# A change to a kernel

A Trainium2 kernel in raw Bass for eight cores. Each change is traced through the code before it is run; then its result is given, and at the end why.

## The inputs

From the reference program:

~~~python
kernel_name = 'mk_macaron_d1_jaxref_1024_57edb3'
def setup_inputs(seed: int = 0):
    np.random.seed(seed)
    _w = jnp.asarray
    def _L0_attn_setup():
        import jax, jax.numpy as jnp
        import numpy as np
        MAX_DIST = 8
        GUIDANCE_WEIGHT = 0.4
        EPS_MAG = 1e-06
        EPS_COS = 1e-08
        EPS_WSUM = 1e-08
        key = jax.random.key(seed)
        k1, k2 = jax.random.split(key)
        embeddings = jax.random.normal(k1, (4, 2048, 1024), dtype=jnp.float32)
        guidance_trajectories = jax.random.normal(k2, (512, 1024), dtype=jnp.float32)
        return {'embeddings': embeddings, 'guidance_trajectories': guidance_trajectories}
    _L0_attn_in = _L0_attn_setup()
    def _L0_ffn_setup():
        import jax, jax.numpy as jnp
        import numpy as np
        EPS = 1e-08
        def _ternary_linear(x, w):
            alpha = jnp.mean(jnp.abs(w))
            w_t = jnp.sign(w) * (jnp.abs(w) > 0.5 * alpha).astype(w.dtype)
            w_q = w + jax.lax.stop_gradient(w_t - w)
            d = x.shape[-1]
            rms = jnp.sqrt(jnp.sum(x * x, axis=-1, keepdims=True)) / jnp.sqrt(jnp.asarray(d, x.dtype))
            x_norm = x / (rms + EPS)
            return jnp.einsum('bsd,fd->bsf', x_norm, w_q)
        key = jax.random.key(seed)
        k1, k2, k3 = jax.random.split(key, 3)
        d_model, d_ff = (1024, 4096)
        B, S = (4, 4096)
        x = jax.random.normal(k1, (B, S, d_model), dtype=jnp.float32)
        w_up = jax.random.normal(k2, (d_ff, d_model), dtype=jnp.float32) * 0.02
        w_down = jax.random.normal(k3, (d_model, d_ff), dtype=jnp.float32) * 0.02
        return {'x': x, 'w_up': w_up, 'w_down': w_down}
    _L0_ffn_in = _L0_ffn_setup()
    _d = {
        "L0_attn_embeddings": _L0_attn_in["embeddings"],
        "L0_attn_guidance_trajectories": _L0_attn_in["guidance_trajectories"],
        "L0_ffn_w_up": _L0_ffn_in["w_up"],
        "L0_ffn_w_down": _L0_ffn_in["w_down"],
    }
    _x0 = _d["L0_attn_embeddings"]
    _d["L0_attn_embeddings"] = jax.random.normal(jax.random.fold_in(jax.random.key(seed), 1), (8, 4096, 1024), dtype=_x0.dtype)
    del _x0
    return _d
~~~

## The kernel

This version passes the check below. Parts that the changes do not touch are left out, as marked.

~~~python
import numpy as np
import concourse.bass as bass
import concourse.mybir as mybir
from concourse.bass_utils import run_bass_kernel_spmd
F32 = mybir.dt.float32
BF16 = mybir.dt.bfloat16
FP8 = mybir.dt.float8e4
AF = mybir.ActivationFunctionType
ALU = mybir.AluOpType
AX = mybir.AxisListType
S, D, G, F = 4096, 1024, 512, 4096
NCORE = 8
B = 256
DT, FT, GT = D // 128, F // 128, G // 128
NP = FT // 2
NQ = DT // 2
def wait(e, sem, value):
    if value > 0:
        e.wait_ge(sem, value)
def build(T=S):
    NB = T // B
    nc = bass.Bass("TRN2", target_bir_lowering=False)
    x_hbm = nc.dram_tensor("xT", [D, T], F32, kind="ExternalInput").ap()
    out_hbm = nc.dram_tensor("out", [D, T], F32, kind="ExternalOutput").ap()
# ... lines 25 to 29 left out
    out_blk = out_hbm.rearrange("(t p) n -> p t n", p=128)
# ... lines 31 to 33 left out
    offs = {}
    def sb(name, cols, dtype, at=None):
        nbytes = cols * mybir.dt.size(dtype)
        if at is None:
            off[0] = (off[0] + 31) // 32 * 32
            at = off[0]
            off[0] += nbytes
        offs[name] = at
        return nc.alloc_sbuf_tensor_at(name, [128, cols], dtype, offset=base + at).ap()
    def tiles(ap, n):
        return ap.rearrange("p (t n) -> p t n", t=n)
    w8u = tiles(sb("w8u", DT * F, FP8), DT)
    w8d = tiles(sb("w8d", FT * D, FP8), DT)
    gsTf = sb("gsT", DT * G, F32)
    gsT = tiles(gsTf, DT)
    gd = tiles(sb("gd", GT * D, F32), GT)
    xn_h = sb("xn_h", DT * B, BF16)
    xn_l = sb("xn_l", DT * B, BF16)
    g_h = tiles(sb("g_h", FT * B, BF16), FT)
    g_l = tiles(sb("g_l", FT * B, BF16), FT)
    X = [sb(f"X{i}", DT * B, F32) for i in range(2)]
    cb = sb("cb", DT * B, F32)
    sq = sb("sq", DT * B, F32)
    dl = sb("dl", DT * B, F32)
    QTf = sb("QT", GT * B, F32, at=offs["dl"])
    QT = tiles(QTf, GT)
    YW = B + 8
    lnf = sb("ln", DT * YW, F32)
    ln = tiles(lnf, DT)
# ... lines 63 to 69 stand in the diff
    sB = sb("sB", B, F32)
    g32 = [sb(f"g32_{i}", 2 * B, F32) for i in range(2)]
    fA = sb("fA", B, F32)
    fB = sb("fB", B, F32)
    sS = sb("sS", B, F32)
    mg = sb("mg", B, F32)
    t2w = sb("t2w", YW, F32)
# ... lines 77 to 85 left out
    lnc = sb("lnc", DT, F32)
    yc = sb("yc", DT * 7, F32)
# ... lines 88 to 92 left out
    thr = sb("thr", 4, F32)
    cols = {n: sb(n, 2, F32) for n in ("mgc", "t2c", "imc", "anc", "rc", "mx", "nb", "sm", "be")}
    assert off[0] <= ARENA, f"SBUF over budget: {off[0]}"
    UP_AT = [offs["gsT"], offs["g_h"], offs["g_l"], offs["gd"], offs["X0"], offs["sq"],
             offs["w8d"], offs["w8d"] + 16384]
    assert offs["X1"] == offs["X0"] + 8192 and offs["dl"] == offs["sq"] + 8192
# ... lines 99 to 105 stand in the diff
    bank = [nc.alloc_psum_tensor(f"bank{i}", [128, 512], F32).ap() for i in range(8)]
    M, O, ST, SIM, IB = bank[0:2], bank[2:4], bank[4], bank[5:7], bank[7]
    NC = 135
    def inf(b, q):
        return (SIM[0], SIM[1], IB, SIM[0])[q] if b == 0 else (IB, SIM[0], SIM[1], IB)[q]
    FIRST = 29
    def sem(name):
        return nc.alloc_semaphore(name)
    s_const, s_band = sem("constants_made"), sem("bands_masked")
    s_wu = [sem(f"wup_piece_{i}") for i in range(8)]
    s_wd = [sem(f"wdn_piece_{i}") for i in range(8)]
    s_wr = {i: sem(f"wdn_piece_again_{i}") for i in range(4, 8)}
    s_guid, s_guidT = sem("guid_loaded"), sem("guidT_loaded")
    s_cb, s_res = sem("x_loaded_for_norm"), [sem(f"x_loaded_residual_{i}") for i in range(2)]
# ... lines 120 to 125 stand in the diff
                                           sem("guid_norm_root"), sem("guid_inverse"), sem("guid_scaled"))
    s_mm1, s_mm2, s_ssq = sem("first_matmul_pair"), sem("second_matmul_pair"), sem("gelu_square_sums")
    s_gelu, s_gsqr, s_rt = sem("gelu_pair"), sem("gelu_squared_pair"), sem("gelu_rms_root")
    s_hi, s_lo, s_acc = sem("gelu_high_pair"), sem("gelu_low_pair"), sem("gelu_square_added")
    s_sc, s_evm, s_x = sem("out_scale_steps"), sem("out_scaled_pair"), sem("residual_added_pair")
    s_xn, s_xh, s_xl = sem("rows_normalised"), sem("rows_high"), sem("rows_low")
    s_t1, s_m1, s_c1, s_q1, s_u1, s_v1, s_r1, s_a1 = (
        sem("n1_row_tree"), sem("n1_mean_pe"), sem("n1_centred"), sem("n1_squared"), sem("n1_square_tree"),
        sem("n1_var_pe"), sem("n1_roots"), sem("n1_scale_steps"))
    s_t2, s_m2, s_c2, s_q2, s_u2, s_v2, s_r2, s_a2 = (
        sem("n2_row_tree"), sem("n2_mean_pe"), sem("n2_centred"), sem("n2_squared"), sem("n2_square_tree"),
        sem("n2_var_pe"), sem("n2_roots"), sem("n2_scale_steps"))
    s_ta, s_ma, s_ca, s_qa, s_ua, s_va, s_ra, s_aa = (
        sem("na_row_tree"), sem("na_mean_pe"), sem("na_centred"), sem("na_squared"), sem("na_square_tree"),
        sem("na_var_pe"), sem("na_root"), sem("na_scale"))
    s_ln, s_lnc, s_dl, s_dq, s_ud, s_mag = (sem("ln_rows"), sem("ln_carried"), sem("steps_taken"),
                                           sem("steps_squared"), sem("step_square_tree"), sem("magnitudes_pe"))
    s_mr, s_th2 = sem("magnitude_roots"), sem("magnitude_tanh")
    s_tk = sem("tanh_carried")
    s_al, s_cc, s_y, s_yc, s_u, s_iw = (sem("alpha_steps"), sem("column_steps"), sem("weighted_steps"),
                                        sem("weighted_carried"), sem("window_sums"), sem("weight_sums"))
    s_sim, s_mx, s_nb, s_exp, s_rs, s_be, s_bd = (sem("sims_tile"), sem("sims_max"), sem("sims_bias"), sem("exp_tile"),
                                                  sem("exp_inverse"), sem("beta"), sem("band_scaled"))
    s_qt, s_qe, s_qf, s_inf, s_ie, s_iv = (sem("q_tile"), sem("q_evacuated"), sem("q_carried"), sem("influence_pair"),
                                          sem("influence_steps"), sem("attention_added"))
    def f1(b):
        return 0 if b == 0 else 2 * b - 1
    def f2(b):
        return 2 * b + 2 if b < NB - 1 else 2 * NB - 1
# ... lines 155 to 158 left out
    def sync_prog(e):
        def rows(w, g):
            return w[g * 128:(g + 1) * 128, :]
        e.dma_start(out=tiles(cb, DT), in_=x_blk[:, :, 0:B]).then_inc(s_cb, 16)
        for g in range(8):
            e.dma_start(out=up[g], in_=rows(wup_hbm, g)).then_inc(s_wu[g], 16)
        e.wait_ge(s_xl, 1)
        e.dma_start(out=tiles(cb, DT), in_=x_blk[:, :, B:2 * B]).then_inc(s_cb, 16)
        for n, g in enumerate(SUMS):
            if g >= 4:
                e.wait_ge(s_tu, UNDER[g - 4] + 1)
            else:
                e.wait_ge(s_absd, 2 * SUMS.index(g + 4) + 2)
            e.dma_start(out=dn[g % 4], in_=rows(wdn_hbm, g)).then_inc(s_wd[g], 16)
        for g in (4, 5):
            e.wait_ge(s_td, g - 3)
            e.dma_start(out=dn[g - 4], in_=rows(wdn_hbm, g)).then_inc(s_wr[g], 16)
        e.wait_ge(s_td, 3)
        e.dma_start(out=tiles(X[0], DT), in_=x_blk[:, :, 0:B]).then_inc(s_res[0], 16)
        for g in (6, 7):
            e.wait_ge(s_td, g - 1)
            e.dma_start(out=dn[g - 6], in_=rows(wdn_hbm, g)).then_inc(s_wr[g], 16)
        e.wait_ge(s_td, 7)
        e.dma_start(out=gsT, in_=guidT_hbm.rearrange("(t p) g -> p t g", p=128)).then_inc(s_guidT, 16)
        e.wait_ge(s_td, 8)
        e.wait_ge(s_gs, 2)
        e.dma_start(out=gd, in_=guid_hbm.rearrange("(t p) d -> p t d", p=128)).then_inc(s_guid, 16)
        for i in range(0, NB):
            if i + 1 < NB:
                b = i + 1
                if b >= 2:
                    e.wait_ge(s_out[b % 2], 16 * (b // 2))
                e.dma_start(out=tiles(X[b % 2], DT),
                            in_=x_blk[:, :, b * B:(b + 1) * B]).then_inc(s_res[b % 2], 16)
            if i + 2 < NB:
                b = i + 2
# ... lines 195 to 204 stand in the diff
        e.memset(tiny, 1e-30).then_inc(s_const, 1)
        e.iota(bandC, pattern=[[-1, 128]], base=7, channel_multiplier=1,
               allow_small_or_imprecise_dtypes=True).then_inc(s_const, 1)
        e.iota(bandP, pattern=[[-1, 8]], base=-121, channel_multiplier=1,
               allow_small_or_imprecise_dtypes=True).then_inc(s_const, 1)
        e.iota(j8, pattern=[[0, 8]], base=-1, channel_multiplier=1,
# ... lines 211 to 231 left out
    def vector_prog(e):
# ... lines 233 to 253 left out
        e.tensor_copy(band0[:, 0:8], j8).then_inc(s_ramp, 1)
        def threshold(k, n):
            lo, hi = (0, NU) if k == 0 else (64, 64 + ND)
            e.tensor_reduce(thr[:, 0:1], wsum[:, lo:hi], AX.X, ALU.add).then_inc(s_th, 1)
            e.wait_ge(s_thp, k + 1)
            e.tensor_scalar_mul(thr[:, 1:2], ST[:, 0:1], 0.5 * D / float(F * D)).then_inc(s_th, 1)
# ... lines 260 to 291 stand in the diff
            e.wait_ge(s_wu[g], 16)
            e.tensor_reduce(wsum[:, UP_SUM[g]:UP_SUM[g] + n], tiles(up[g][:, 0:512 * n], n), AX.X, ALU.add,
                            apply_absolute_value=True).then_inc(s_abs, 1)
        def tree(dst, src, done, n):
            e.tensor_add(dst[:, 0:4 * B], src[:, 0:4 * B], src[:, 4 * B:8 * B]).then_inc(done, 1)
            e.wait_ge(done, n + 1)
            e.tensor_add(dst[:, 0:2 * B], dst[:, 0:2 * B], dst[:, 2 * B:4 * B]).then_inc(done, 1)
            e.wait_ge(done, n + 2)
            e.tensor_add(dst[:, 0:B], dst[:, 0:B], dst[:, B:2 * B]).then_inc(done, 1)
        def scale_rows(c, scale, s_scale, v):
            e.wait_ge(s_scale, v)
            e.tensor_mul(tiles(c, DT), tiles(c, DT), wide(scale, DT)).then_inc(s_xn, 1)
        def split_rows(f, c):
            e.wait_ge(s_xn, f + 1)
            wait(e, s_mm1, 16 * f)
            if f == 1:
                e.wait_ge(s_td, 8)
# ... lines 309 to 316 left out
        def ffn_low(f, p):
            k = 16 * f + p
            g = g32[p % 2]
            e.wait_ge(s_gelu, k + 1)
            gh = g_h[:, 2 * p:2 * p + 2, :]
            gl = g_l[:, 2 * p:2 * p + 2, :]
            e.wait_ge(s_hi, k + 1)
            e.tensor_sub(gl, pairs(g), gh).then_inc(s_lo, 1)
        def ffn_add(f, p):
            k = 16 * f + p
            g = g32[p % 2]
            e.wait_ge(s_gsqr, k + 1)
            if p == 0:
                wait(e, s_ssq, f)
                e.tensor_copy(acc, g).then_inc(s_acc, 1)
            else:
                e.wait_ge(s_acc, k)
                e.tensor_add(acc, acc, g).then_inc(s_acc, 1)
        def ffn_pair(f, p):
            ffn_low(f, p)
            ffn_add(f, p)
        def ffn_scale(f):
            e.wait_ge(s_rt, f + 1)
            wait(e, s_x, 4 * f)
# ... lines 341 to 343 left out
        def ffn_out(f, q, x, res):
# ... lines 345 to 353 left out
            e.tensor_add(xs, o, xs).then_inc(s_x, 1)
        def n1_mean(b):
            e.wait_ge(s_cb, 16 * (b + 1))
            if b >= 2:
                e.wait_ge(s_u, 8 * (b - 1))
            if b == 2:
                e.wait_ge(s_ie, FIRST)
            wait(e, s_v1, b)
            if b == 1:
                e.wait_ge(s_tu, 4)
            tree(lnf, cb, s_t1, 3 * b)
        def n1_centre(b):
            e.wait_ge(s_m1, b + 1)
            m = (SIM[0] if b >= 2 else ST)[:, 0:B]
            e.tensor_sub(tiles(cb, DT), tiles(cb, DT), wide(m, DT)).then_inc(s_c1, 1)
        def n1_var(b):
            e.wait_ge(s_q1, b + 1)
            tree(lnf, lnf, s_u1, 3 * b)
        def n1_scale(b):
            rms_scale(fA, fB, s_r1, s_a1, 2 * b)
            scale_rows(cb, fA, s_a1, 2 * b + 2)
        def n1_rows(b):
            split_rows(f1(b), cb)
        def n2_mean(b):
            e.wait_ge(s_iv, 4 * b + 4)
            tree(sq, X[b % 2], s_t2, 3 * b)
        def n2_centre(b):
            e.wait_ge(s_m2, b + 1)
            e.wait_ge(s_inf, 4 * b + 4)
            e.tensor_sub(tiles(dl, DT), tiles(X[b % 2], DT), wide(ST[:, 0:B], DT)).then_inc(s_c2, 1)
# ... lines 384 to 386 left out
        def n2_rows(b):
            rms_scale(sA, sB, s_r2, s_a2, 2 * b)
            scale_rows(dl, sA, s_a2, 2 * b + 2)
            split_rows(f2(b), dl)
        def na_mean(b):
            e.wait_ge(s_x, 4 * f1(b) + 4)
            wait(e, s_v2, b)
            tree(sq, X[b % 2], s_ta, 3 * b)
        def na_centre(b):
            e.wait_ge(s_ma, b + 1)
            e.wait_ge(s_v1, min(b + 2, NB))
            e.tensor_sub(ln[:, :, 1:B + 1], tiles(X[b % 2], DT), wide(ST[:, 0:B], DT)).then_inc(s_ca, 1)
# ... lines 399 to 404 left out
        def na_rows(b):
            e.wait_ge(s_aa, b + 1)
            e.tensor_mul(ln[:, :, 1:B + 1], ln[:, :, 1:B + 1], wide(sB, DT)).then_inc(s_ln, 1)
        def na_steps(b):
            e.wait_ge(s_ln, b + 1)
            before = lnc.unsqueeze(2) if b else ln[:, :, 1:2]
            e.tensor_copy(ln[:, :, 0:1], before).then_inc(s_lnc, 1)
            e.wait_ge(s_lnc, 2 * b + 1)
            e.tensor_copy(lnc.unsqueeze(2), ln[:, :, B:B + 1]).then_inc(s_lnc, 1)
            e.tensor_sub(tiles(dl, DT), ln[:, :, 1:B + 1], ln[:, :, 0:B]).then_inc(s_dl, 1)
# ... lines 415 to 417 left out
        def at_alpha(b):
# ... lines 419 to 424 left out
            e.scalar_tensor_tensor(al, mg, 1e-6, al, ALU.is_gt, ALU.mult).then_inc(s_al, 1)
        def at_columns(b):
# ... lines 427 to 438 left out
            e.scalar_tensor_tensor(c["rc"], c["mgc"], 1e-6, c["rc"], ALU.is_gt, ALU.mult).then_inc(s_cc, 1)
        def at_max(b, k):
            t = 2 * b + k
            e.wait_ge(s_sim, t + 1)
            e.reduce_max(cols["mx"][:, k:k + 1], SIM[k], AX.X).then_inc(s_mx, 1)
# ... lines 444 to 447 left out
        def at_beta(b, k):
            t = 2 * b + k
            sl = slice(k, k + 1)
            e.wait_ge(s_exp, t + 1)
            e.reciprocal(cols["sm"][:, sl], cols["sm"][:, sl]).then_inc(s_rs, 1)
            e.wait_ge(s_rs, t + 1)
            e.scalar_tensor_tensor(cols["be"][:, sl], cols["t2c"][:, sl], 0.4, cols["sm"][:, sl],
# ... lines 455 to 458 left out
            e.tensor_scalar(bs[k], band0 if t == 0 else band, cols["be"][:, sl], None, ALU.mult).then_inc(s_bd, 1)
        def at_weighted(b):
            y = ln
            e.wait_ge(s_al, 3 * b + 3)
            e.tensor_mul(y[:, :, 7:B + 7], tiles(dl, DT), wide(al, DT)).then_inc(s_y, 1)
            if b:
                e.wait_ge(s_yc, 2 * b)
                e.tensor_copy(y[:, :, 0:7], tiles(yc, DT)).then_inc(s_yc, 1)
# ... lines 467 to 473 left out
            e.tensor_copy(tiles(yc, DT), y[:, :, B:B + 7]).then_inc(s_yc, 1)
        W = [0.1 + 0.9 * k / 7.0 for k in range(8)]
        def at_window(b, ks):
            y, u = ln, tiles(sq, DT)
            for k in ks:
                src = y[:, :, k:k + B]
                if k == 0:
                    e.wait_ge(s_yc, 2 * b + 2)
                    e.wait_ge(s_mag, b + 1)
                    e.tensor_scalar(u, src, 0.6 * W[0], None, ALU.mult).then_inc(s_u, 1)
                else:
                    e.wait_ge(s_u, 8 * b + k)
                    e.scalar_tensor_tensor(u, src, 0.6 * W[k], u, ALU.mult, ALU.add).then_inc(s_u, 1)
        def at_first_window():
            y, u = ln, tiles(sq, DT)
# ... lines 489 to 500 left out
        def at_weights(b):
# ... lines 502 to 505 left out
            for k in range(8):
                src = t2w[:, k:k + B]
                if k == 0:
                    e.wait_ge(s_yc, 2 * b + 2)
                    wait(e, s_iv, 4 * b)
                    e.tensor_scalar(iw, src, W[0], None, ALU.mult).then_inc(s_iw, 1)
                else:
                    e.wait_ge(s_iw, n)
                    e.scalar_tensor_tensor(iw, src, W[k], iw, ALU.mult, ALU.add).then_inc(s_iw, 1)
# ... lines 515 to 532 left out
        def q_carry(b):
            e.wait_ge(s_qe, 2 * b + 2)
            near = [tiles(SIM[k][:, 0:3 * NC], 3)[:, :, 128:135] for k in range(2)]
            last = [ST[:, k * NC + 128:k * NC + 135] for k in range(2)]
            if b:
                e.wait_ge(s_qf, 3 * b)
                e.tensor_add(QT[:, :, 0:7], QT[:, :, 0:7], tiles(qc, GT)).then_inc(s_qf, 1)
# ... lines 540 to 544 left out
            e.tensor_copy(tiles(qc, GT)[:, 0:3, :], near[1])
            e.tensor_copy(qc[:, 21:28], last[1]).then_inc(s_qf, 1)
        def at_out(b, q):
            n = FIRST + 8 * b + 2 * q
            sl = slice(2 * q * B, (2 * q + 2) * B)
# ... lines 550 to 554 left out
            e.tensor_add(sq[:, sl], inf(b, q), sq[:, sl]).then_inc(s_ie, 1)
            e.wait_ge(s_ie, n + 1)
            e.tensor_mul(tiles(sq[:, sl], 2), tiles(sq[:, sl], 2), wide(iw, 2)).then_inc(s_ie, 1)
            e.wait_ge(s_ie, n + 2)
            e.tensor_add(X[b % 2][:, sl], X[b % 2][:, sl], sq[:, sl]).then_inc(s_iv, 1)
# ... lines 560 to 575 left out
        n1_mean(0)
        abs_sum(0)
        n1_centre(0)
        abs_sum(1)
        n1_var(0)
        n1_scale(0)
        n1_rows(0)
        for g in (3, 4, 6, 7):
            abs_sum(g)
# ... lines 585 to 623 stand in the diff
        for p in range(NP):
            ffn_low(1, p)
            if p == 0:
                na_centre(0)
            if p == 1:
                guidance_inverse()
# ... lines 630 to 649 left out
            if p == 13:
                at_weighted(0)
                at_beta(0, 0)
                at_beta(0, 1)
            if p == 14:
                at_window(0, (0, 1))
# ... lines 656 to 666 stand in the diff
        at_out(0, 1)
        at_out(0, 2)
        ffn_out(1, 1, X[1], None)
        at_out(0, 3)
        n2_mean(0)
        n1_mean(2)
        n2_centre(0)
        n2_var(0)
        ffn_out(1, 2, X[1], None)
        n1_centre(2)
# ... lines 677 to 683 stand in the diff
            if 0 < i < NB - 1:
                for p in range(NP):
                    ffn_pair(f, p)
                    if p == 2:
                        q_carry(i)
                    if p in (5, 7, 9, 11):
# ... lines 690 to 693 left out
                if n1:
                    n1_mean(i + 2)
# ... lines 696 to 698 left out
                ffn_out(f, 0, X[b % 2], (s_res[b % 2], 16 * (b // 2 + 1)))
                if n1:
                    n1_centre(i + 2)
                n2_rows(i)
                ffn_out(f, 1, X[b % 2], None)
                if n1:
                    n1_var(i + 2)
                ffn_out(f, 2, X[b % 2], None)
                if n1:
                    n1_scale(i + 2)
                ffn_out(f, 3, X[b % 2], None)
# ... lines 710 to 715 stand in the diff
                    if p == 4:
                        na_centre(i + 1)
                    if p == 7:
                        na_var(i + 1)
                    if p == 11:
                        na_scale(i + 1)
# ... lines 722 to 727 left out
            if n1:
                n1_rows(i + 2)
            ffn_scale(f)
            ffn_out(f, 0, X[i % 2], None)
            if n1:
# ... lines 733 to 736 left out
                at_window(i + 1, (0, 1))
                ffn_out(f, 1, X[i % 2], None)
                at_window(i + 1, (2, 3))
                at_beta(i + 1, 0)
                at_max(i + 1, 1)
                at_window(i + 1, (4, 5))
                ffn_out(f, 2, X[i % 2], None)
                at_beta(i + 1, 1)
                at_window(i + 1, (6, 7))
                at_weights(i + 1)
                ffn_out(f, 3, X[i % 2], None)
            elif nx:
# ... lines 749 to 752 left out
                at_window(i + 1, (0, 1))
                at_beta(i + 1, 0)
                at_max(i + 1, 1)
                at_window(i + 1, (2, 3))
                at_beta(i + 1, 1)
                at_window(i + 1, (4, 5))
                q_carry(i + 1)
                at_window(i + 1, (6, 7))
                at_weights(i + 1)
                at_out(i + 1, 0)
                ffn_out(f, 1, X[i % 2], None)
# ... lines 764 to 768 left out
                ffn_out(f, 2, X[i % 2], None)
                n2_var(i + 1)
                n2_rows(i + 1)
                ffn_out(f, 3, X[i % 2], None)
            else:
                for q in range(1, NQ):
                    ffn_out(f, q, X[i % 2], None)
    def scalar_prog(e):
        def square(dst, src, done):
            e.activation(dst, src, AF.Square).then_inc(done, 1)
        def roots(psum, s_pe, v, a, b, done):
            e.wait_ge(s_pe, v)
            e.activation(a, psum, AF.Sqrt, bias=tiny).then_inc(done, 1)
            e.activation(b, psum, AF.Sqrt, bias=eps5).then_inc(done, 1)
        def n1_square(b):
            e.wait_ge(s_c1, b + 1)
            square(lnf[:, 0:DT * B], cb, s_q1)
        def n1_roots(b):
            if b:
# ... lines 788 to 794 stand in the diff
            e.activation(g32[p % 2], M[p % 2], AF.Gelu).then_inc(s_gelu, 1)
            wait(e, s_mm2, 4 * f)
# ... lines 797 to 805 stand in the diff
            e.activation(sS, IB[:, 0:B], AF.Sqrt, bias=tiny).then_inc(s_rt, 1)
        def magnitudes_of(src, col, done, n):
            wait(e, done, n)
            e.activation(junk, src, AF.Abs, accum_out=wsum[:, col:col + 1]).then_inc(done, 1)
        def abs_sum_up(g, n):
# ... lines 811 to 830 stand in the diff
                e.wait_ge(s_mm1, 16)
            if t >= 3:
                e.wait_ge(s_td, t - 2)
# ... lines 834 to 840 stand in the diff
        abs_sum_up(2, 0)
        abs_sum_up(5, 2)
        e.wait_ge(s_wu[7], 16)
        magnitudes_of(up[7][:, 2048:4096], 48, s_absh, 4)
# ... lines 845 to 863 stand in the diff
            for k in range(2):
                e.wait_ge(s_qt, 2 * b + k + 1)
                e.copy(QT[:, 0:3, 128 * k:128 * k + 128], tiles(SIM[k][:, 0:3 * NC], 3)[:, :, 0:128])
            e.copy(tiles(QT[:, 3, :], 2), tiles(ST[:, 0:2 * NC], 2)[:, :, 0:128]).then_inc(s_qe, 2)
        def n2_square(b):
            e.wait_ge(s_c2, b + 1)
            square(sq, dl, s_q2)
        def n2_roots(b):
            if b >= 1:
                e.wait_ge(s_xn, f2(b - 1) + 1)
            e.wait_ge(s_ln, b + 1)
            roots(ST[:, 0:B], s_v2, b + 1, sA, sB, s_r2)
        def na_square(b):
            e.wait_ge(s_ca, b + 1)
            e.activation(tiles(sq, DT), ln[:, :, 1:B + 1], AF.Square).then_inc(s_qa, 1)
        def na_root(b):
            e.wait_ge(s_va, b + 1)
            wait(e, s_a2, 2 * b)
            e.activation(sB, ST[:, 0:B], AF.Sqrt, bias=eps5).then_inc(s_ra, 1)
# ... lines 883 to 885 left out
        def magnitudes(b):
            e.wait_ge(s_mag, b + 1)
            wait(e, s_al, 3 * b)
            e.activation(mg, ST[:, 0:B], AF.Sqrt, bias=tiny, scale=float(D)).then_inc(s_mr, 1)
            wait(e, s_nb, 2 * b)
            e.activation(cols["mgc"], ST[:, B:B + 2], AF.Sqrt, bias=tiny, scale=float(D)).then_inc(s_mr, 1)
# ... lines 892 to 895 left out
            wait(e, s_be, 2 * b)
            e.activation(cols["t2c"], cols["mgc"], AF.Tanh, scale=2.0).then_inc(s_th2, 1)
        def softmax_exp(b, k):
# ... lines 899 to 901 left out
            wait(e, s_qt, t - 1)
            e.activation(P[k], SIM[k], AF.Exp, scale=cols["rc"][:, k:k + 1], bias=cols["nb"][:, k:k + 1],
                         accum_out=cols["sm"][:, k:k + 1]).then_inc(s_exp, 1)
        for p in range(NP):
            ffn_pair(1, p)
            if p == 0:
                e.wait_ge(s_gn, 1)
                e.activation(gsq[:, 512:1024], IB, AF.Sqrt, bias=tiny, scale=float(D)).then_inc(s_grt, 1)
# ... lines 910 to 916 left out
                magnitudes(0)
            if p == 12:
                softmax_exp(0, 0)
                softmax_exp(0, 1)
        q_copies(0)
        ffn_root(1)
# ... lines 923 to 929 stand in the diff
            if 0 < i < NB - 1:
                for p in range(NP):
                    ffn_pair(f, p)
                    if p == 2:
                        q_copies(i)
                ffn_root(f)
                n2_square(i)
                n2_roots(i)
                if n1:
                    n1_square(i + 2)
                    n1_roots(i + 2)
# ... lines 941 to 946 stand in the diff
                    na_root(i + 1)
            if nx:
                step_square(i + 1)
            ffn_root(f)
            if nx:
                magnitudes(i + 1)
# ... lines 953 to 960 left out
    def tensor_prog(e):
        def spread(out, src, done):
            e.matmul(out, ones, src, start=True, stop=True).then_inc(done, 1)
        e.wait_ge(s_const, 1)
        def n1_mean(b):
            e.wait_ge(s_t1, 3 * b + 3)
            if b >= 2:
                e.wait_ge(s_ie, FIRST + 8 * (b - 2) + (7 if b == 2 else 3))
# ... lines 969 to 980 stand in the diff
            if p == 0:
                e.wait_ge(s_xl, f + 1)
            wait(e, s_hi, k - 1)
            for h in range(2):
                ft = 2 * p + h
                out = M[p % 2][:, h * B:(h + 1) * B]
                for t in range(DT):
                    w = w8u[:, t, ft * 128:(ft + 1) * 128]
                    e.matmul(out, w, xn_h[:, t * B:(t + 1) * B], start=(t == 0), stop=False)
                    inst = e.matmul(out, w, xn_l[:, t * B:(t + 1) * B], start=False, stop=(t == DT - 1))
            inst.then_inc(s_mm1, 1)
        def ffn_quarter(f, q, halves=(0, 1)):
            if halves[0] == 0:
# ... lines 994 to 1003 stand in the diff
                        elif ft >= 24 and ft % 2 == 0:
                            e.wait_ge(s_lo, 16 * f + ft // 2 + 1)
                    w = w8d[:, t, ft * 128:(ft + 1) * 128]
                    e.matmul(out, w, g_h[:, ft, :], start=(ft == 0), stop=False)
                    inst = e.matmul(out, w, g_l[:, ft, :], start=False, stop=(ft == FT - 1))
                if t == 0:
                    e.wait_ge(s_acc, 16 * f + 16)
                    if f:
                        e.wait_ge(s_rt, f)
                    if f == 1:
                        e.wait_ge(s_grt, 1)
                    elif f % 2:
                        e.wait_ge(s_ie, FIRST + 8 * (f // 2) + 7)
                    square_sums()
            if halves[-1] == 1:
                inst.then_inc(s_mm2, 1)
# ... lines 1020 to 1022 left out
        def sims(b, k):
# ... lines 1024 to 1028 left out
            if b + 1 < NB:
                if b >= 1:
                    e.wait_ge(s_c1, b + 2)
                    e.wait_ge(s_r1, 2 * b + 4)
            for t in range(DT):
                inst = e.matmul(SIM[k], dl[:, t * B + k * 128:t * B + k * 128 + 128], gsT[:, t, :],
                                start=(t == 0), stop=(t == DT - 1))
            inst.then_inc(s_sim, 1)
        def q_tile(b, k):
            e.wait_ge(s_bd, 2 * b + k + 1)
            e.wait_ge(s_exp, 2 * b + k + 1)
            if k == 0:
                e.wait_ge(s_mr, 2 * b + 2)
                wait(e, s_qf, 3 * b)
            for gt in range(GT):
                out = SIM[k][:, gt * NC:(gt + 1) * NC] if gt < 3 else ST[:, k * NC:(k + 1) * NC]
                inst = e.matmul(out, P[k][:, gt * 128:(gt + 1) * 128], bs[k][:, 0:NC], start=True, stop=True)
            inst.then_inc(s_qt, 1)
# ... lines 1047 to 1058 left out
                for gt in range(GT):
                    inst = e.matmul(inf(b, q)[:, h * B:(h + 1) * B], gd[:, gt, t * 128:(t + 1) * 128], QT[:, gt, :],
                                    start=(gt == 0), stop=(gt == GT - 1))
            inst.then_inc(s_inf, 1)
        n1_mean(0)
        n1_var(0)
        e.wait_ge(s_th, 1)
# ... lines 1066 to 1084 stand in the diff
            spread(IB, gsq[:, 0:512], s_gn)
        def n2_mean(b):
            e.wait_ge(s_t2, 3 * b + 3)
            e.wait_ge(s_qf, 3 * b + 3)
            spread(ST[:, 0:B], sq[:, 0:B], s_m2)
        def n2_var(b):
            e.wait_ge(s_u2, 3 * b + 3)
            e.wait_ge(s_c2, b + 1)
            spread(ST[:, 0:B], sq[:, 0:B], s_v2)
        def na_mean(b):
            e.wait_ge(s_ta, 3 * b + 3)
            wait(e, s_r2, 2 * b)
# ... lines 1097 to 1110 left out
        for p in range(NP):
            ffn_pair(1, p)
            if p == 0:
                guidance_norms()
                na_mean(0)
            if p == 4:
                na_var(0)
            if p == 8:
                sims(0, 0)
            if p == 9:
# ... lines 1121 to 1130 stand in the diff
        ffn_quarter(1, 1)
        ffn_quarter(1, 2, (0,))
        influence(0, 3)
        ffn_quarter(1, 2, (1,))
        n2_mean(0)
        n1_mean(2)
# ... lines 1137 to 1143 stand in the diff
            if 0 < i < NB - 1:
                for p in range(NP):
                    ffn_pair(f, p)
                    if p == 1:
                        q_tile(i, 0)
                        q_tile(i, 1)
                    if p in (4, 6, 8, 10):
                        influence(i, (p - 4) // 2)
                ffn_quarter(f, 0, (0,))
                n2_mean(i)
                ffn_quarter(f, 0, (1,))
                if n1:
                    n1_mean(i + 2)
                ffn_quarter(f, 1, (0,))
                n2_var(i)
                ffn_quarter(f, 1, (1,))
                ffn_quarter(f, 2)
                if n1:
                    n1_var(i + 2)
                ffn_quarter(f, 3)
# ... lines 1164 to 1169 stand in the diff
                    na_var(i + 1)
            ffn_quarter(f, 0)
            if nx:
                magnitudes(i + 1)
                sims(i + 1, 0)
            if n1:
                ffn_quarter(f, 1)
                sims(i + 1, 1)
                ffn_quarter(f, 2)
                ffn_quarter(f, 3)
            elif nx:
                b = i + 1
                sims(b, 1)
                ffn_quarter(f, 1, (0,))
                q_tile(b, 0)
                q_tile(b, 1)
                ffn_quarter(f, 1, (1,))
# ... lines 1187 to 1189 left out
                ffn_quarter(f, 2, (0,))
                influence(b, 3)
                ffn_quarter(f, 2, (1,))
                n2_mean(b)
                ffn_quarter(f, 3, (0,))
                n2_var(b)
                ffn_quarter(f, 3, (1,))
            else:
                for q in range(1, NQ):
                    ffn_quarter(f, q)
# ... lines 1200 to 1220 left out
~~~

## The check

Each version is built for the chip and then run in the instruction-level simulator with its race detector on. The run must end, and the outputs must be finite and agree with the reference within bounds. A version can fail by a data race, a semaphore race, a deadlock, NaN or inf, wrong values, a read of memory that it has not written, or a refusal by the build. The simulator fills memory that was never written with NaN and refuses most reads of bytes that still belong to an earlier tile.

## Change 1, to the kernel above

~~~diff
--- before.py
+++ after.py
@@ -63,7 +63,7 @@
     P = [sb(f"P{i}", G, F32) for i in range(2)]
     gsq = sb("gsq", DT * G, F32, at=offs["gd"])
     tern = sb("tern", 4096, FP8, at=offs["P0"])
-    sgu = [sb(f"sgu{i}", 4096, FP8, at=offs["ln"] + 4096 * i) for i in range(2)]
+    sgu = [sb(f"sgu{i}", 4096, FP8, at=offs["ln"] + 4096 * i) for i in range(2)] + [tern]
     sgd = [tern, sb("sgd1", 4096, FP8, at=offs["xn_h"]), sb("sgd2", 4096, FP8, at=offs["xn_l"])]
     acc = sb("acc", 2 * B, F32)
     sA = sb("sA", B, F32)
@@ -99,7 +99,7 @@
     up = [sb(f"up{i}", 4096, F32, at=at) for i, at in enumerate(UP_AT)]
     UNDER = [0, 3, 4, 5]
     dn = [sb(f"dn{i}", 4096, F32, at=UP_AT[u]) for i, u in enumerate(UNDER)]
-    SUMS = [4, 0, 5, 6, 1, 7, 2, 3]
+    SUMS = [4, 5, 0, 6, 1, 7, 2, 3]
     junk = sb("junk", 2048, BF16, at=offs["mg"])
     assert offs["ones"] - offs["mg"] >= 4096
     NU, ND = 49, 19
@@ -120,6 +120,7 @@
     s_out = [sem(f"out_stored_{i}") for i in range(2)]
     s_ramp, s_abs, s_absd = sem("ramps_scaled"), sem("wup_abs_sums"), sem("wdn_abs_sums")
     s_absh, s_abse = sem("wup_abs_sums_scalar"), sem("wdn_last_abs_sums")
+    s_tuh, s_tdh = sem("wup_first_half_ternary"), sem("wdn_first_half_ternary")
     s_cu, s_cd, s_su, s_sd = sem("wup_compares"), sem("wdn_compare"), sem("wup_signs"), sem("wdn_signs")
     s_th, s_thp, s_tu, s_td = sem("threshold_steps"), sem("threshold_spread"), sem("wup_ternary"), sem("wdn_ternary")
     s_gsq, s_gt, s_gn, s_grt, s_gi, s_gs = (sem("guid_squares"), sem("guid_square_tree"), sem("guid_norms_pe"),
@@ -195,10 +196,14 @@
                 e.wait_ge(s_xl, f1(b - 1) + 1)
                 e.dma_start(out=tiles(cb, DT), in_=x_blk[:, :, b * B:(b + 1) * B]).then_inc(s_cb, 16)
             if i >= 0:
-                e.wait_ge(s_x, 4 * f2(i) + 4)
-                e.dma_start(out=out_blk[:, :, i * B:(i + 1) * B], in_=tiles(X[i % 2], DT)).then_inc(s_out[i % 2], 16)
+                n = 4 if i == NB - 1 else 1
+                for q in range(n):
+                    e.wait_ge(s_x, 4 * f2(i) + 4 - n + q + 1)
+                    t = slice(q * DT // n, (q + 1) * DT // n)
+                    e.dma_start(out=out_blk[:, t, i * B:(i + 1) * B],
+                                in_=tiles(X[i % 2], DT)[:, t, :]).then_inc(s_out[i % 2], 16)
         for k in range(2):
-            e.wait_ge(s_out[k], 16 * ((NB + 1 - k) // 2))
+            e.wait_ge(s_out[k], 16 * ((NB + 1 - k) // 2 + (3 if k == (NB - 1) % 2 else 0)))
     def gpsimd_prog(e):
         e.memset(ones, 1.0 / D).then_inc(s_const, 1)
         e.memset(eps5, 1e-5).then_inc(s_const, 1)
@@ -260,32 +265,42 @@
             e.wait_ge(s_th, n + 2)
             e.tensor_scalar_mul(thr[:, 2:3], thr[:, 1:2], -1.0).then_inc(s_th, 1)
             e.wait_ge(s_th, n + 3)
-        def by_compares(src, dst, compared, n, done):
-            e.tensor_scalar(tern, src, thr[:, 2:3], None, ALU.is_lt, saturate=False).then_inc(compared, 1)
-            e.wait_ge(compared, n + 1)
-            n_t = dst.shape[1]
-            e.scalar_tensor_tensor(dst, tiles(src, n_t), thr[:, 1:2], tiles(tern, n_t),
-                                   ALU.is_gt, ALU.subtract, saturate=False).then_inc(done, 1)
+        def compare(src, out, done):
+            e.tensor_scalar(out, src, thr[:, 2:3], None, ALU.is_lt, saturate=False).then_inc(done, 1)
+        def by_compare(src, dst, lt, done):
+            e.scalar_tensor_tensor(dst, src, thr[:, 1:2], lt, ALU.is_gt, ALU.subtract, saturate=False).then_inc(done, 1)
         def by_signs(src, dst, signs, done):
             n_t = dst.shape[1]
             e.scalar_tensor_tensor(dst, tiles(src, n_t), thr[:, 1:2], tiles(signs, n_t),
                                    ALU.is_gt, ALU.min, saturate=False).then_inc(done, 1)
+        def ternary_first_up():
+            src, lt = tiles(up[0], DT), tiles(tern, DT)
+            for h in range(2):
+                sl = slice(256 * h, 256 * h + 256)
+                compare(src[:, :, sl], lt[:, :, sl], s_cu)
+                e.wait_ge(s_cu, h + 1)
+                by_compare(src[:, :, sl], w8u[:, :, sl], lt[:, :, sl], s_tu if h else s_tuh)
+        def compare_up(g):
+            e.wait_ge(s_tu, g)
+            compare(up[g], tern, s_cu)
         def ternary_up(g):
             dst = w8u[:, :, g * 512:(g + 1) * 512]
-            if 1 <= g <= 3:
+            if g <= 3:
                 e.wait_ge(s_su, g)
-                by_signs(up[g], dst, sgu[(g - 1) % 2], s_tu)
+                by_signs(up[g], dst, sgu[g - 1], s_tu)
             else:
-                wait(e, s_tu, g)
-                by_compares(up[g], dst, s_cu, max(g - 3, 0), s_tu)
+                e.wait_ge(s_cu, g - 1)
+                by_compare(tiles(up[g], DT), dst, tiles(tern, DT), s_tu)
+        def ternary_first_down():
+            e.wait_ge(s_tu, 8)
+            for h in range(2):
+                sl = slice(2048 * h, 2048 * h + 2048)
+                compare(dn[0][:, sl], tern[:, sl], s_cd)
+                e.wait_ge(s_cd, h + 1)
+                by_compare(tiles(dn[0][:, sl], 1), w8d[:, 0:1, sl], tiles(tern[:, sl], 1), s_td if h else s_tdh)
         def ternary_down(t):
-            src, dst = dn[t if t < 4 else t % 2], w8d[:, t:t + 1, :]
-            if t == 0:
-                e.wait_ge(s_tu, 8)
-                by_compares(src, dst, s_cd, 0, s_td)
-            else:
-                e.wait_ge(s_sd, t)
-                by_signs(src, dst, sgd[t % 3], s_td)
+            e.wait_ge(s_sd, t)
+            by_signs(dn[t if t < 4 else t % 2], w8d[:, t:t + 1, :], sgd[t % 3], s_td)
         UP_SUM = {0: 0, 1: 8, 3: 16, 4: 24, 6: 32, 7: 40}
         def abs_sum(g):
             n = 4 if g == 7 else 8
@@ -585,39 +600,44 @@
         e.wait_ge(s_abs, 6)
         e.wait_ge(s_absh, 5)
         threshold(0, 0)
-        for g in range(3):
-            ternary_up(g)
-        for g in range(3, 8):
-            for p in (2 * g - 6, 2 * g - 5):
-                if g == 3 and p == 0:
-                    e.wait_ge(s_tu, 3)
-                ffn_pair(0, p)
-            ternary_up(g)
-        for p in range(10, NP):
-            ffn_pair(0, p)
+        ternary_first_up()
+        ternary_up(1)
+        ternary_up(2)
+        for p in range(NP):
+            g = 3 + p // 2
+            if p == 0:
+                e.wait_ge(s_tu, 3)
+            ffn_low(0, p)
+            if p % 2 == 0 and 4 <= g < 8:
+                compare_up(g)
+            if p == 11:
+                n1_mean(1)
+            if p == 14:
+                n1_centre(1)
+            ffn_add(0, p)
+            if p % 2 == 0 and g == 3 or p % 2 and 4 <= g < 8:
+                ternary_up(g)
         e.wait_ge(s_wd[3], 16)
         e.tensor_reduce(wsum[:, 79:83], tiles(dn[3][:, 0:2048], 4), AX.X, ALU.add,
                         apply_absolute_value=True).then_inc(s_abse, 1)
         e.wait_ge(s_abse, 1)
         e.wait_ge(s_absd, 15)
         threshold(1, 3)
-        ternary_down(0)
+        ternary_first_down()
         ternary_down(1)
+        n1_var(1)
         ternary_down(2)
         ternary_down(3)
         ffn_scale(0)
         ffn_out(0, 0, X[0], (s_res[0], 16))
-        n1_mean(1)
+        n1_scale(1)
         ternary_down(4)
         ternary_down(5)
-        n1_centre(1)
         ternary_down(6)
         ffn_out(0, 1, X[0], None)
         ternary_down(7)
-        n1_var(1)
+        n1_rows(1)
         ffn_out(0, 2, X[0], None)
-        n1_scale(1)
-        n1_rows(1)
         guidance_norms()
         ffn_out(0, 3, X[0], None)
         na_mean(0)
@@ -656,11 +676,11 @@
             if p == 15:
                 at_window(0, (2, 3))
             ffn_add(1, p)
+        at_window(0, (4, 5))
         q_carry(0)
         ffn_scale(1)
-        at_window(0, (4, 5))
+        at_window(0, (6, 7))
         ffn_out(1, 0, X[1], (s_res[1], 16))
-        at_window(0, (6, 7))
         at_first_window()
         at_weights(0)
         at_out(0, 0)
@@ -677,7 +697,6 @@
         n2_rows(0)
         n1_var(2)
         ffn_out(1, 3, X[1], None)
-        n1_scale(2)
         for i in range(NB):
             nx, n1 = i + 1 < NB, i + 2 < NB
             f = f1(i + 1)
@@ -710,6 +729,8 @@
             f = f2(i)
             for p in range(NP):
                 ffn_pair(f, p)
+                if i == 0 and p == 2:
+                    n1_scale(2)
                 if nx:
                     if p == 0:
                         na_mean(i + 1)
@@ -788,7 +809,7 @@
                 e.wait_ge(s_a1, 2 * b)
                 e.wait_ge(s_xn, f1(b - 1) + 1)
             roots((SIM[1] if b >= 2 else ST)[:, 0:B], s_v1, b + 1, fA, fB, s_r1)
-        def ffn_pair(f, p):
+        def ffn_gelu(f, p):
             k = 16 * f + p
             e.wait_ge(s_mm1, k + 1)
             wait(e, s_acc, k - 1)
@@ -797,9 +818,14 @@
             if f == 0 and p == 0:
                 e.wait_ge(s_tu, 2)
             e.activation(g_h[:, 2 * p:2 * p + 2, :], pairs(M[p % 2]), AF.Gelu).then_inc(s_hi, 1)
+        def ffn_square(f, p):
+            k = 16 * f + p
             e.wait_ge(s_gelu, k + 1)
             e.wait_ge(s_lo, k + 1)
             square(g32[p % 2], g32[p % 2], s_gsqr)
+        def ffn_pair(f, p):
+            ffn_gelu(f, p)
+            ffn_square(f, p)
         def ffn_root(f):
             e.wait_ge(s_ssq, f + 1)
             wait(e, s_evm, 4 * f)
@@ -811,20 +837,18 @@
             e.wait_ge(s_wu[g], 16)
             for h in range(2):
                 magnitudes_of(up[g][:, 2048 * h:2048 * h + 2048], 44 + n + h, s_absh, n + h)
-        def abs_sum_down(n):
-            g = SUMS[n]
-            e.wait_ge(s_wd[g], 16)
-            for h in range(2 if n < 7 else 1):
-                if n == 0 and h == 0:
-                    e.wait_ge(s_absh, 5)
-                lo = 2048 * h if n < 7 else 2048
-                magnitudes_of(dn[g % 4][:, lo:lo + 2048], 64 + 2 * n + h, s_absd, 2 * n + h)
+        def abs_sum_down(m):
+            n, h = m // 2, m % 2 if m < 14 else 1
+            e.wait_ge(s_wd[SUMS[n]], 16)
+            if m == 0:
+                e.wait_ge(s_absh, 5)
+            magnitudes_of(dn[SUMS[n] % 4][:, 2048 * h:2048 * h + 2048], 64 + m, s_absd, m)
         def signs_up(g):
             if g == 1:
                 e.wait_ge(s_th, 2)
             if g == 3:
-                e.wait_ge(s_tu, 2)
-            e.activation(sgu[(g - 1) % 2], up[g], AF.Sign, bias=thr[:, 1:2], saturate=False).then_inc(s_su, 1)
+                e.wait_ge(s_tu, 1)
+            e.activation(sgu[g - 1], up[g], AF.Sign, bias=thr[:, 1:2], saturate=False).then_inc(s_su, 1)
         def signs_down(t):
             if t == 1:
                 e.wait_ge(s_th, 5)
@@ -834,7 +858,6 @@
             if t >= 4:
                 e.wait_ge(s_wr[t], 16)
             e.activation(sgd[t % 3], dn[t if t < 4 else t % 2], AF.Sign, bias=thr[:, 1:2], saturate=False).then_inc(s_sd, 1)
-        SUM_AT = {0: 0, 3: 1, 5: 2, 7: 3, 9: 4, 11: 5, 13: 6, 15: 7}
         e.wait_ge(s_const, 7)
         n1_square(0)
         n1_roots(0)
@@ -845,19 +868,18 @@
         for g in (1, 2, 3):
             signs_up(g)
         for p in range(NP):
-            ffn_pair(0, p)
-            if p in SUM_AT:
-                abs_sum_down(SUM_AT[p])
+            ffn_gelu(0, p)
+            if p:
+                abs_sum_down(p - 1)
+            ffn_square(0, p)
+        n1_square(1)
         signs_down(1)
         signs_down(2)
         signs_down(3)
         ffn_root(0)
-        signs_down(4)
-        signs_down(5)
-        signs_down(6)
-        n1_square(1)
-        signs_down(7)
         n1_roots(1)
+        for t in range(4, 8):
+            signs_down(t)
         e.wait_ge(s_guidT, 16)
         square(gsq, gsTf, s_gsq)
         def q_copies(b):
@@ -923,7 +945,6 @@
         n2_square(0)
         n2_roots(0)
         n1_square(2)
-        n1_roots(2)
         for i in range(NB):
             nx, n1 = i + 1 < NB, i + 2 < NB
             f = f1(i + 1)
@@ -941,6 +962,8 @@
             f = f2(i)
             for p in range(NP):
                 ffn_pair(f, p)
+                if i == 0 and p == 1:
+                    n1_roots(2)
                 if nx and p == 6:
                     na_square(i + 1)
                 if nx and p == 10:
@@ -969,12 +992,14 @@
             else:
                 wait(e, s_r1, 2 * b)
                 if b:
-                    e.wait_ge(s_th, 6)
+                    e.wait_ge(s_th, 3)
             spread((SIM[0] if b >= 2 else ST)[:, 0:B], lnf[:, 0:B], s_m1)
         def n1_var(b):
             e.wait_ge(s_u1, 3 * b + 3)
             if b >= 2:
                 e.wait_ge(s_ie, FIRST + 8 * (b - 2) + 5)
+            if b == 1:
+                e.wait_ge(s_th, 6)
             spread((SIM[1] if b >= 2 else ST)[:, 0:B], lnf[:, 0:B], s_v1)
         def ffn_pair(f, p):
             k = 16 * f + p
@@ -994,10 +1019,12 @@
                 wait(e, s_x, 4 * f + q - 1)
             for h in halves:
                 t = 2 * q + h
-                if f == 0:
+                if f == 0 and t:
                     e.wait_ge(s_td, t + 1)
                 out = O[q % 2][:, h * B:(h + 1) * B]
                 for ft in range(FT):
+                    if f == 0 and t == 0 and ft % 16 == 0:
+                        e.wait_ge(s_td if ft else s_tdh, 1)
                     if q == 0 and h == 0:
                         if ft == 0:
                             e.wait_ge(s_lo, 16 * f + 12)
@@ -1066,19 +1093,20 @@
         e.wait_ge(s_r1, 2)
         spread(ST[:, 0:1], thr[:, 0:1], s_thp)
         for p in range(NP):
-            if p % 2 == 0:
+            if p == 0:
+                e.wait_ge(s_tuh, 1)
+            elif p == 1 or p % 2 == 0:
                 e.wait_ge(s_tu, p // 2 + 1)
             ffn_pair(0, p)
+            if p == 13:
+                n1_mean(1)
         e.wait_ge(s_th, 4)
+        e.wait_ge(s_c1, 2)
         spread(ST[:, 0:1], thr[:, 0:1], s_thp)
         ffn_quarter(0, 0)
-        ffn_quarter(0, 1, (0,))
-        n1_mean(1)
-        ffn_quarter(0, 1, (1,))
-        ffn_quarter(0, 2)
-        ffn_quarter(0, 3, (0,))
         n1_var(1)
-        ffn_quarter(0, 3, (1,))
+        for q in range(1, NQ):
+            ffn_quarter(0, q)
         def guidance_norms():
             e.wait_ge(s_gt, 3)
             e.wait_ge(s_rt, 1)
@@ -1121,10 +1149,10 @@
                 sims(0, 1)
             if p == 10:
                 magnitudes(0)
-            if p == 14:
-                q_tile(0, 0)
-                q_tile(0, 1)
-        ffn_quarter(1, 0)
+        ffn_quarter(1, 0, (0,))
+        q_tile(0, 0)
+        q_tile(0, 1)
+        ffn_quarter(1, 0, (1,))
         influence(0, 0)
         influence(0, 1)
         influence(0, 2)
@@ -1137,7 +1165,6 @@
         ffn_quarter(1, 3, (0,))
         n2_var(0)
         ffn_quarter(1, 3, (1,))
-        n1_var(2)
         for i in range(NB):
             nx, n1 = i + 1 < NB, i + 2 < NB
             f = f1(i + 1)
@@ -1164,6 +1191,8 @@
             f = f2(i)
             for p in range(NP):
                 ffn_pair(f, p)
+                if i == 0 and p == 0:
+                    n1_var(2)
                 if nx and p == 3:
                     na_mean(i + 1)
                 if nx and p == 9:
~~~

### Trace

1. Hunks in diff order.
- `sgu` gains a third entry, `tern` (4096 bytes over P0 and P1).
- `SUMS` is reordered to [4,5,0,6,1,7,2,3].
- New semaphores `s_tuh` and `s_tdh`.
- The last block's store is split in four on `s_out`, with a new final count.
- Vector: compare and subtract become separate steps, and the first up and down pieces are done in halves (`tern`, `w8u`, `w8d`, `s_cu`, `s_cd`).
- Vector: the loop of `f=0` now holds `n1_mean(1)` and `n1_centre(1)`. `n1_var(1)`, `n1_scale(1)` and `n1_rows(1)` move (`lnf`, `cb`, ST).
- Vector: window steps (4,5) and (6,7) move, and `n1_scale(2)` moves.
- Scalar: `ffn_pair` is split, and `abs_sum_down` goes by half piece.
- Scalar: `signs_up(3)` waits for 1. `n1_square(1)` and `n1_roots(1)` move ahead of `signs_down(4..7)`, and `n1_roots(2)` moves.
- Tensor: `n1_mean(1)`, `n1_var(1)`, `n1_var(2)` and `q_tile(0,*)` move, with changed waits on `s_th`, `s_c1`, `s_tuh` and `s_tdh`.

2. `tern` as `sgu[2]`. Scalar's `signs_up(3)` writes it after `e.wait_ge(s_tu, 1)`, which the second-half `by_compare` raises. The Trainium skill's PSUM page calls the VectorE queue strict FIFO, and the first-half read is issued earlier on it. `ternary_up(3)` reads `sgu[2]` after `s_su` 3 and brings `s_tu` to 4. `compare_up(4)` waits for 4 before overwriting `tern`. Closed.

3. `s_cu` counts. The first piece gives 2, and `compare_up(4)` makes 3. `ternary_up(4)` waits for `g - 1` = 3. At g=7 the compare at p=8 makes 6, and the wait at p=9 is for 6. The counts agree.

4. First half of up. `lt[:, :, 0:256]` goes to `w8u[:, :, 0:256]`, which is what tensor pair 0 (ft 0 and 1) reads after `s_tuh` 1. Pair 1 reads columns 256:512 after `s_tu` 1. Pair 14 waits for `s_tu` 8, which vector raises at p=9. There is no cycle here.

5. Loads under `SUMS`. g=4 waits `s_tu` 1, g=5 waits 4, g=0 waits `s_absd` 2, g=6 waits `s_tu` 5, g=1 waits `s_absd` 4, g=7 waits `s_tu` 6, g=2 waits `s_absd` 8 and g=3 waits 12. Scalar sums half m=p−1 at pair p: g=5 at p=3, g=0 at p=5, g=6 at p=7 and g=3 at p=15. Each of those loads depends only on earlier pairs. Fifteen increments match `s_absd` 15, and column 64+14=78 is followed by vector's 79:83. Does scalar block on itself at p=7? `s_tu` 5 comes after vector's add at p=3, which needs scalar's square of p=3, already issued. Closed.

6. ST. `n1_mean(1)` writes it after `s_th` 3, so threshold 0 has read its column. The second threshold spread waits for `s_c1` 2, the centre's read of ST. `n1_var(1)` waits for `s_th` 6, past the read at `s_th` 5. ST is ordered throughout this phase. `lnf` over `sgu[0..1]` is held by `e.wait_ge(s_tu, 4)`.

7. First down piece. Halves of 2048 columns match ft 0..15 under `s_tdh` and ft 16..31 under `s_td` 1. `signs_down(3)` writes `tern` after `s_td` 1. Matched.

8. Progress around the moved roots. Scalar runs `n1_square(1)`, `signs_down(1..3)`, `ffn_root(0)`, `n1_roots(1)`, `signs_down(4..7)`. Vector reaches `n1_var(1)` after `ternary_down(1)`, tensor spreads it after quarter 0, and `s_v1` 2 frees scalar. Vector's `n1_scale(1)` then gets `s_r1` 4. No deadlock appears.

9. Which orderings did the moved `n1_roots(1)` carry? After `signs_down`, scalar runs `e.wait_ge(s_guidT, 16)` and `square(gsq, gsTf, s_gsq)`. `gsq` is `sb("gsq", DT * G, F32, at=offs["gd"])`, 16384 bytes. `dn[1]` is placed at `UP_AT[UNDER[1]]` = `UP_AT[3]` = `offs["gd"]`, also 16384 bytes. These are the same bytes.

10. Who still reads `dn[1]`? `ternary_down(7)` on vector calls `by_signs(dn[7 % 2], ...)`, so it reads all of `dn[1]` and then raises `s_td` to 8. Scalar's write of `gsq` therefore needs `s_td` 8.

11. Before the change, scalar ran `signs_down(7)`, `n1_roots(1)`, then the square. The roots waited for `s_v1` 2, which followed vector's `n1_var(1)`, issued after `ternary_down(7)`. So the write came after the read.

12. After the change, what is left? `n1_roots(1)` waits for an `n1_var(1)` that now precedes `ternary_down(2)`. `signs_down(7)` waits only for `s_td` 5 and `s_wr[7]`. `s_guidT` comes from sync's load after `e.wait_ge(s_td, 7)`, which covers `dn[0]` (piece 6) but not piece 7. `square` itself waits on nothing. No path from `s_td` 8 to this square remains. Vector even places `ffn_out(0, 1)` between `ternary_down(6)` and `ternary_down(7)`, which delays the read. The engines run independently and only semaphores order them, as the Trainium skill's architecture page states. The guidT transfer time makes an overlap less likely but orders nothing. This is an unordered write against a read in SBUF.

13. Could the omitted lines hold the missing wait? The scalar lines from `for g in (1, 2, 3)` to `square(gsq, gsTf, s_gsq)` all appear in the hunk, as do `signs_down` and the `square` helper, and so does sync's guidT wait. The fault rests on printed lines.

14. Remaining places. The last block is 15 and `f2` = 31, so the four store waits are 125 to 128. `s_out[1]` totals 7+4 = 11 increments of 16, and the final wait is 16·(8+3). `n1_var(2)` on tensor after pair 0, the roots after scalar pair 1 and `n1_scale(2)` at vector p=2 run in producer order. The omitted parts of `sims` and `at_first_window` do not affect step 12.

15. Forecast: counts, shapes and progress hold. The certain flaw is the lost order between vector's read of `dn[1]` in `ternary_down(7)` and scalar's `gsq` write at the same offset. The race detector should report it. If the read happened to finish first the values would be right, so wrong values rank below the race.

Verdict before the run: it fails with a data race (chance of passing: 6 in 100).

### Result

The version failed with a data race.

~~~text
RaceCondition: Single-core race (core 0)
WRITE(gsq_60) without proper synchronization with prior op READ(dn1_111) which is DVE instruction #112, but this WRITE is only synchronized with DVE instructions through #109.
Prior Instruction I-5494 : DVE TensorScalarPtr out=[dt.float8e4@w8d_44_set+28672:[[32768, 128], [1, 4096]]] in=[dt.float32@dn1_111_set:[[4096, 128], [1, 4096]], dt.float32@thr_92_set+1:[[4, 128], [1, 1]], dt.float8e4@sgd1_64_set:[[4096, 128], [1, 4096]]] op0=AluOpType.is_gt reverse0=False op1=AluOpType.min reverse1=False apply_transpose=False is_tensor_scalar_addr=False is_scalar_tensor_tensor=True is_tensor_tensor_scan=False negate_second_output=False  update:S[wdn_ternary]++1
Current Instruction I-487 : ACT Activation out=[dt.float32@gsq_60_set:[[4096, 128], [1, 4096]]] in=[dt.float32@gsT_45_set:[[4096, 128], [1, 4096]], 0, 1, 0] func=ActivationFunctionType.Square  update:S[guid_squares]++1
~~~

## Trying a fix

Steps 9 to 12 found this: WRITE(gsq_60) is scalar's `square(gsq, gsTf, s_gsq)`, and READ(dn1_111), DVE #112, is `ternary_down(7)`. ACT is synchronized only through #109. The repair supplies `s_td` 8 directly before the square, leaving the moved roots early.

~~~diff
--- before.py
+++ after.py
@@ -882,4 +882,5 @@
             signs_down(t)
         e.wait_ge(s_guidT, 16)
+        e.wait_ge(s_td, 8)
         square(gsq, gsTf, s_gsq)
         def q_copies(b):
~~~

The eighth `s_td` increment belongs to the instruction that reads `dn[1]`, so the square now follows that read. Everything the read needs from scalar, including `signs_down(7)`, `ffn_root(0)` and `n1_roots(1)`, is issued earlier, so no cycle appears. No count or space changes. The remaining risk is a second fault that this one hid, perhaps around the moved `q_tile(0, *)` or `n1_var(2)`, where some lines are left out. Chance of passing: 82 in 100.

The patched version passed the check.

The run confirms that `e.wait_ge(s_td, 8)` removes the reported race and that no second fault or deadlock shows in the check; the patched version was not run on a chip. The patch cures the fault. It gives up only a start of the guidance square before `ternary_down(7)` has finished, and keeps the whole change. The risk named for `q_tile(0, *)` and `n1_var(2)` was a guess at left-out lines, and none showed.

## Why change 1 failed

The Trainium skill's architecture page gives the deciding rule: engines run in parallel and synchronize only through semaphores, so when one engine reads bytes under one name and another engine later writes them under a second name, a semaphore path must lead from that read to that write. Before the change the square was ordered by accident, because `n1_roots(1)` waited for a spread that followed `n1_var(1)`, issued after `ternary_down(7)`.

A chip is exposed too: if the square wrote early, `ternary_down(7)` could make its `is_gt` comparison on squared guidance values instead of weights, while its signs still came from the weights. No run shows how often the guidT load's duration would hide this.

The trace in hindsight. Steps 9 to 12 decided it, and they hold. Step 8 is incomplete rather than false: it checked that the moved roots make progress, and step 9 then asked what order they had carried.

The trace named no second fault, and none showed.

Step 13 misplaces some lines: the `square` helper, sync's guidT wait and the `s_td` wait of `signs_down` are printed in the kernel listing, not in the hunk. Its conclusion, that the fault rests on printed lines, stands.

To carry over. When a wait chain such as `n1_var` to `n1_roots` is moved earlier, list every later read or write that relied on it for its order, and check each buffer placed with `at=` against the last reads and writes of the other names for those bytes.
